# A change to a kernel

A Trainium2 kernel in raw Bass. Each change is traced through the code before it is run; then its result is given, and at the end why.

## The inputs

The reference program's inputs, by name, type and shape:

~~~text
L0_attn_x: float32 [2, 1024, 128]
L0_attn_Wq: float32 [128, 128]
L0_attn_Wk: float32 [128, 128]
L0_attn_Wv: float32 [128, 128]
L0_attn_Wo: float32 [128, 128]
L0_attn_Wd: float32 [1, 128]
L0_attn_bd: float32 [1]
L0_attn_out_scale: float32 [1]
L0_ffn_routers: float32 [4, 128, 16]
L0_ffn_W1: float32 [16, 128, 512]
L0_ffn_W2: float32 [16, 512, 128]
L1_attn_W_ctrl: float32 [128, 864]
L1_attn_b_ctrl: float32 [864]
L1_attn_W_block: float32 [64, 2, 2]
L1_attn_qconv_w: float32 [128, 4]
L1_attn_kconv_w: float32 [128, 4]
L1_attn_vconv_w: float32 [128, 4]
L1_attn_rms_m_w: float32 [8]
L1_attn_rms_v_w: float32 [128]
L1_attn_W_out: float32 [256, 128]
L1_attn_b_out: float32 [128]
L1_ffn_router_w: float32 [8, 128]
L1_ffn_router_b: float32 [8]
L1_ffn_expert_w: float32 [8, 128, 128]
L1_ffn_expert_b: float32 [8, 128]
~~~

## The kernel

This version passes the check below. Parts that the changes do not touch are left out, as marked.

~~~python
import math
import concourse.bass as bass
from concourse import mybir
from contextlib import ExitStack
F32 = mybir.dt.float32
BF16 = mybir.dt.bfloat16
I32 = mybir.dt.int32
ALU = mybir.AluOpType
ACT = mybir.ActivationFunctionType
AX_X = mybir.AxisListType.X
def build(nc, ins, out):
    x_in = ins["L0_attn_x"]
    B, S, D = x_in.shape
    P = 128
    N = B * S
    NT = N // P
    TB = S // P
    routers, W1, W2 = ins["L0_ffn_routers"], ins["L0_ffn_W1"], ins["L0_ffn_W2"]
    L, _, E = routers.shape
# ... lines 20 to 23 left out
    G = 4
    NG = NT // G
# ... lines 26 to 28 left out
    E1 = ins["L1_ffn_expert_w"].shape[0]
    HD = ins["L1_attn_rms_m_w"].shape[0]
    H = D // HD
    K = ins["L1_attn_qconv_w"].shape[1]
    NCTRL = ins["L1_attn_W_ctrl"].shape[1]
    sizes = [D, D // 2, D, D, D, D, H, H, D]
    OFF = [sum(sizes[:n]) for n in range(len(sizes) + 1)]
    HS = 2
    HP = H // HS
    DP = D // HS
    CH = P // HS
    C = N // CH
    NC = S // C
    CB = 512 // C
    SB = 512 // DP
    XN = 2 * HD * HP * HD
    QR = 4
    JP = P // DP
    CG = 4
    NCG = NC // CG
    VL = 16
    VC = S // VL
# ... lines 51 to 62 stand in the diff
    y_dram = nc.dram_tensor("results", [N + NS * P, D], F32, kind="Internal")
    with ExitStack() as ctx:
        def sb(name, shape, dt=F32):
            return ctx.enter_context(nc.sbuf_tensor(name, shape, dt))
        def sem(name):
            return ctx.enter_context(nc.semaphore(name))
        PS = ctx.enter_context(nc.psum_tensor("PS", [P, 8, 512], F32))
# ... lines 70 to 73 left out
        xcur = xrow[:, :, 0:D]
        xT = sb("xT", [P, N])
# ... lines 76 to 79 left out
        vtok = sb("vtok", [P, NT, D])
# ... lines 81 to 83 left out
        ident = sb("ident", [P, P])
# ... lines 85 to 88 left out
        after = sb("after", [P, P])
# ... lines 90 to 101 left out
        stat = sb("stat", [P, 3, NT])
# ... lines 103 to 131 left out
        wc = sb("wc", [P, NCTRL])
# ... lines 133 to 135 left out
        rw1 = sb("rw1", [P, E1])
        rb1 = sb("rb1", [P, E1])
        taps = sb("taps", [P, 3, K])
        cosb = sb("cosb", [P, S])
        plane_tmp = sb("plane_tmp", [P, S])
        cbias = sb("cbias", [P, 3])
        pbias = sb("pbias", [P, 5])
# ... lines 143 to 146 left out
        nwblk = sb("nwblk", [P, 4])
# ... lines 148 to 153 left out
        headsel = sb("headsel", [P, H])
# ... lines 155 to 157 left out
        perm = sb("perm", [P, P])
        seqmean = sb("seqmean", [P, B])
        eps_col = sb("eps_col", [P, 1])
        eps_kq = sb("eps_kq", [P, 1])
# ... lines 162 to 164 left out
        nstd = wraw[:, :, :].rearrange("p n d -> p (n d)").rearrange("p (n m) -> p n m", n=2)
# ... lines 166 to 170 left out
        mpair = scratch[:, 6 * VC:6 * VC + 4 * VP].rearrange("p (r i c) -> p r i c", r=2, i=2)
        zpair = scratch[:, 8 * VC:8 * VC + 2 * VP].rearrange("p (r c) -> p r c", r=2)
        yodd = scratch[:, 9 * VC:9 * VC + 2 * VP].rearrange("p (r c) -> p r c", r=2)
        y0 = sb("y0", [P, 2, VC])
        lg1 = tcmpbuf[:, :].rearrange("p (n t e) -> p n t e", n=4, e=E1)
        sel = selbuf[:, :].rearrange("p (t e) -> p t e", t=NT)
        rev1 = rev[:, E - E1:E]
        U = 2 * S
# ... lines 179 to 185 stand in the diff
        cos_part = (plane_tmp[:, :], angp, W1s[:, 7 * S:8 * S], cosp)
        mpl = slotbuf[:, :].rearrange("p (r i t) -> p r i t", r=2, i=2)
        zneg = hbuf[:, :].rearrange("p (r t) -> p r t", r=2)
        Mt = mpl.rearrange("p r i (t c) -> p r i t c", t=VL)
        Zt = zneg.rearrange("p r (t c) -> p r t c", t=VL)
        Kc = qT[:, :].rearrange("p (t h i) -> p t h i", t=C, h=HP)
        Qc = kT[:, :].rearrange("p (t h i) -> p t h i", t=C, h=HP)
        Vc = vtok[:, :, :].rearrange("p t d -> p (t d)").rearrange("p (t h i) -> p t h i", t=C, h=HP)
# ... lines 194 to 204 left out
        QT0 = u[2][:, 0:HD * CH].rearrange("p (q m c) -> p q m c", q=HS, c=CH)
# ... lines 206 to 220 left out
        selT = abraw[:, :, :].rearrange("p t h -> p (t h)")
        def part_rows(q):
            return slice(q * DP, (q + 1) * DP)
# ... lines 224 to 234 left out
        layer_x = sem("layer_x")
        xt_tr = sem("xt_tr")
        xt_ready = sem("xt_ready")
# ... lines 238 to 245 left out
        ld_tok = [sem(f"ld_tok{g}") for g in range(NG)]
# ... lines 247 to 261 left out
        centred = sem("centred")
        squared = sem("squared")
        ln_var = sem("ln_var")
        ln_std = sem("ln_std")
# ... lines 266 to 279 left out
        pads = sem("pads")
        xstate0 = sem("xstate0")
        pa_mm = sem("pa_mm")
        pa_ev = sem("pa_ev")
        pd_mm = sem("pd_mm")
# ... lines 285 to 290 stand in the diff
        sincos = sem("sincos")
        cos_ready = sem("cos_ready")
        prod_ready = sem("prod_ready")
        len_ready = sem("len_ready")
# ... lines 295 to 302 left out
        rT_ev = sem("rT_ev")
# ... lines 304 to 313 left out
        y1_ev = sem("y1_ev")
# ... lines 315 to 318 left out
        vec_done = sem("vec_done")
# ... lines 320 to 338 left out
        oinv_tr = sem("oinv_tr")
        m_ready = sem("m_ready")
        out_mm = sem("out_mm")
# ... lines 342 to 349 stand in the diff
        PI_DOWN = 3.1415925
        ROUND = 1.5 * 2 ** 23
        y_tiles = y_dram[0:N, :].rearrange("(t p) d -> p t d", p=P)
# ... lines 353 to 358 left out
        def _(sp):
# ... lines 360 to 375 left out
            def load(dst, src):
                sp.dma_start(dst, src).then_inc(ld_l1, 16)
# ... lines 378 to 434 left out
        def _(pool):
            seq = [0]
            def step(ins_):
                seq[0] += 1
                ins_.then_inc(pool_seq, 1)
                pool.wait_ge(pool_seq, seq[0])
# ... lines 441 to 515 left out
            pool.memset(pre[:, 2, :, 0:K - 1], 0.0).then_inc(pads, 1)
            pool.wait_ge(xt_tr, NG * (L + 1))
# ... lines 518 to 520 left out
            def vec_join(m, z, m0, z0, m_out, z_out, n, op):
                for r in range(2):
                    seq[0] += 1
                    pool.tensor_tensor(vprod[:, r, :, :, 0:n], m[:, r, :, :].unsqueeze(2).to_broadcast([P, 2, 2, n]),
                                       m0, ALU.mult).then_inc(pool_seq, 1)
                step(pool.tensor_tensor(yprod[:, :, :, 0:n], m, z0.unsqueeze(1).to_broadcast([P, 2, 2, n]), ALU.mult))
                seq[0] += 1
                pool.tensor_tensor(m_out, vprod[:, :, 0, :, 0:n], vprod[:, :, 1, :, 0:n], ALU.add).then_inc(pool_seq, 1)
                step(pool.tensor_tensor(ysum[:, :, 0:n], yprod[:, :, 0, 0:n], yprod[:, :, 1, 0:n], ALU.add))
                return pool.tensor_tensor(z_out, ysum[:, :, 0:n], z, op)
# ... lines 531 to 552 stand in the diff
                    pool.wait_ge(rT_mm, t - QR + 1)
                pool.tensor_tensor(qX[t % QR], X[(t + 1) % 2], Qc[:, t, :, :].unsqueeze(1).to_broadcast([P, 2 * HD, HP, HD]),
                                   ALU.mult).then_inc(r_ready, 1)
                if t < 4:
# ... lines 557 to 559 left out
                    else:
                        pool.tensor_tensor(zneg[:, r, :], zneg[:, r, :], swt[:, r, :], ALU.mult).then_inc(planes_ready, 1)
# ... lines 562 to 576 stand in the diff
                for b in range(B):
                    pool.wait_ge(s_ready[b], CG * (g + 1) - 1)
                    c0 = b * NC + g * CG
                    pool.tensor_tensor(BDS[:, g % 2, b, :, :].rearrange("p c (j h) -> p (c j) h", h=HP),
                                       Sall[:, c0:c0 + CG, :].rearrange("p c j -> p (c j)").unsqueeze(2).to_broadcast([P, CG * HD, HP]),
                                       headin[:, :].unsqueeze(1).to_broadcast([P, CG * HD, HP]),
                                       ALU.mult).then_inc(bds_ready, 1)
        @block.vector
        def _(dve):
            seq = [0]
            def step(ins_):
                seq[0] += 1
                ins_.then_inc(dve_seq, 1)
                dve.wait_ge(dve_seq, seq[0])
            def norm_mean(n, g):
                tt = slice(g * G, (g + 1) * G)
                if n == 0:
                    dve.wait_ge(ld_x[g], 16)
                else:
                    dve.wait_ge(ld_tok[g], 16 * L)
# ... lines 597 to 600 left out
                dve.tensor_tensor(xcur[:, tt, :], xres[:, tt, :], stat[:, 0, tt].unsqueeze(2).to_broadcast([P, G, D]),
                                  ALU.subtract).then_inc(centred, 1)
            def norm_var(n, g):
                tt = slice(g * G, (g + 1) * G)
                dve.wait_ge(squared, n * NG + g + 1)
                step(dve.tensor_reduce(stat[:, 1, tt], xT[:, g * 512:(g + 1) * 512].rearrange("p (t d) -> p t d", t=G),
                                       AX_X, ALU.add))
                dve.tensor_scalar(stat[:, 1, tt], stat[:, 1, tt], 1.0 / D, 1e-5, ALU.mult, ALU.add).then_inc(ln_var, 1)
            def norm_scale(n, g):
                tt = slice(g * G, (g + 1) * G)
                dve.wait_ge(ln_std, n * NG + g + 1)
                step(dve.reciprocal(stat[:, 1, tt], stat[:, 2, tt]))
                dve.tensor_tensor(xcur[:, tt, :], xcur[:, tt, :], stat[:, 1, tt].unsqueeze(2).to_broadcast([P, G, D]),
                                  ALU.mult).then_inc(layer_x, 1)
            def layernorm(n):
                for g in range(NG + 2):
                    if g < NG:
                        norm_mean(n, g)
                    if 1 <= g <= NG:
                        norm_var(n, g - 1)
                    if g >= 2:
                        norm_scale(n, g - 2)
                dve.wait_ge(layer_x, (n + 1) * NG)
# ... lines 624 to 724 left out
            for l in range(L):
# ... lines 726 to 729 left out
                if l == 0:
                    dve.wait_ge(dec_sig, 1)
                    dve.tensor_scalar(ldec[:, 1, :], ldec[:, 1, :], 1e-8, None, ALU.add).then_inc(dec_eps, 1)
# ... lines 733 to 745 left out
            layernorm(1)
            job = [3]
            def bank():
                dve.wait_ge(pd_mm, job[0] + 1)
# ... lines 750 to 759 stand in the diff
                    if j < K - 1:
                        step(c)
# ... lines 762 to 802 stand in the diff
            step(dve.tensor_reduce(first[:, :], lg1[:, 3, :, :], AX_X, ALU.max))
            step(dve.tensor_tensor(lg1[:, 0, :, :], lg1[:, 3, :, :], first[:, :].unsqueeze(2).to_broadcast([P, NT, E1]),
                                   ALU.is_equal))
            dve.wait_ge(ex1, 1)
            step(dve.tensor_reduce(esum[:, :], lg1[:, 2, :, :], AX_X, ALU.add))
            step(dve.reciprocal(wprob[:, :], esum[:, :]))
# ... lines 809 to 813 left out
            dve.wait_ge(pa_ev, V_EV)
            SUM_AT = [(C // NT * G) * (g + 1) + 4 for g in range(NG - 1)]
            def expert_sum(g):
                tt = slice(g * G, (g + 1) * G)
                dve.wait_ge(ysum_mm, (g + 1) * G)
                dve.tensor_tensor(xres[:, tt, :], xres[:, tt, :], PS[:, 6 + g % 2, :].rearrange("p (t d) -> p t d", t=G),
                                  ALU.add).then_inc(ysum_ev, 1)
# ... lines 821 to 913 left out
            def reads(n):
                half = ORDER[n]
                dve.wait_ge(corr_mm, B * (NC // 2 if half % 2 == 0 else NC))
                src = PS[:, half, :].rearrange("p (c t) -> p c t", t=C)
                cc = slice(half * (CH // NG), (half + 1) * (CH // NG))
                dve.tensor_tensor(oT[:, half * 512:(half + 1) * 512].rearrange("p (c t) -> p c t", t=C), src,
                                  olocT[:, :, cc].rearrange("p t c -> p c t"), ALU.add).then_inc(o_ready, 1)
            def lengths(n):
                half = ORDER[n]
                dve.wait_ge(ostd_ready, n + 1)
                dve.reciprocal(oinv[:, half * G * H:(half + 1) * G * H],
                               ostd[:, half * G * H:(half + 1) * G * H]).then_inc(oinv_ready, 1)
# ... lines 926 to 932 left out
            def result(n):
                half = ORDER[n]
                tt = slice(half * G, (half + 1) * G)
# ... lines 936 to 941 left out
                dve.tensor_tensor(xres[:, tt, :], xres[:, tt, :], xcur[:, tt, :], ALU.add).then_inc(x3_ready, 1)
# ... lines 943 to 951 left out
            lengths(3)
# ... lines 953 to 955 left out
            normed(3)
            result(2)
# ... lines 958 to 978 stand in the diff
                    bank = PS[:, 5 + n % 3, :]
                    if n < 2 * NG:
                        dst = (qT, kT)[n // NG][:, (n % NG) * 512:(n % NG + 1) * 512]
                    else:
                        g = n - 2 * NG
                        dst = vtok[:, g * G:(g + 1) * G, :].rearrange("p t d -> p (t d)")
                    act.activation(dst, bank, ACT.Copy).then_inc(qkv_ready, 1)
            def attention(b):
                for j in reversed(range(TB)):
# ... lines 988 to 991 left out
                    act.activation(wdec[:, n % 2, 0:w], dist[:, S - w:S], ACT.Exp,
                                   scale=ldec[:, 2, b * TB + j:b * TB + j + 1]).then_inc(decay_w, 1)
                act.wait_ge(ret_mm, (b + 1) * TB)
                for h in range(S // 512):
                    if b:
                        act.wait_ge(proj_mm, b * (TB // G))
                    act.activation(retT[:, h * 512:(h + 1) * 512], PS[:, 4 + h, :], ACT.Copy).then_inc(ret_ev, 1)
            def tile_act(l, i, c):
                k = i * R + c
                at = l * NS
                if 1 <= c <= NS:
# ... lines 1003 to 1005 left out
                    act.activation(hTs[:, (c - 1) % 2, :], PS[:, 2 + (c - 1) % 2, :], ACT.Silu).then_inc(h_act, 1)
                if c >= 2:
# ... lines 1008 to 1010 left out
                    if c >= R + 2:
                        act.wait_ge(y_put[r], passed(l, i, c - 2 - R) * 16)
# ... lines 1013 to 1019 stand in the diff
                    act.wait_ge(dec_eps, 1)
                    act.activation(ldec[:, 1, :], ldec[:, 0, :], ACT.Sigmoid).then_inc(dec_sig, 1)
# ... lines 1022 to 1028 left out
                    tile_act(l, 0, k)
                with act.Fori(0, (NS - PRE) // R) as i:
                    for n in range(R):
# ... lines 1032 to 1098 stand in the diff
                act.wait_ge(rT_mm, G * (g + 1))
                tt = slice(g * G, (g + 1) * G)
                bank = PS[:, g % 4, :].rearrange("p (t q c) -> p q t c", t=G, q=HS)
                for n, dst in enumerate((qeffT, olocT)):
                    for q in range(HS):
                        o = act.activation(dst[part_rows(q), tt, :], bank[part_rows(n), q, :, :], ACT.Copy)
                o.then_inc(rT_ev, 1)
            act.wait_ge(ab_ready, 1)
            act.wait_ge(xstate0, 1)
            def expert_scale(n):
# ... lines 1109 to 1113 left out
                for e in range(n % 2 * (E1 // 2), (n % 2 + 1) * (E1 // 2)):
                    o = act.activation(scaled[:, t % 2, e, :], PS[:, 4 + e // 4, e % 4 * D:(e % 4 + 1) * D], ACT.Copy,
                                       scale=sel[:, t, e:e + 1])
                if n % 2:
                    o.then_inc(y1_ev, 1)
            for t in range(C):
# ... lines 1120 to 1127 left out
                if 2 <= t < 2 + NG:
                    g = t - 2
                    act.wait_ge(gate_mm, g + 1)
                    act.activation(gate[:, g * G:(g + 1) * G, :].rearrange("p t d -> p (t d)"), PS[:, 7, :],
                                   ACT.Sigmoid).then_inc(gate_ev, 1)
                expert_scale(t)
            act.wait_ge(trans_mm, 1)
            act.activation(QT0.rearrange("p q m c -> p m q c"), PS[:, 6, :].rearrange("p (m q c) -> p m q c", q=HS, c=CH),
# ... lines 1136 to 1142 stand in the diff
            act.activation(QT.rearrange("p (m j) c -> p j m c", j=JP), PS[:, 0, :].rearrange("p (j m c) -> p j m c", j=JP, c=CH),
# ... lines 1144 to 1150 stand in the diff
                act.wait_ge(vinv_ready, 1)
                g = ORDER[half]
                for t in range(g * G, (g + 1) * G):
                    o = act.activation(vproj[:, t, :], PS[:, 6 + half % 2, t % G * D:(t % G + 1) * D],
                                       ACT.Copy, scale=vinv[:, t:t + 1])
                o.then_inc(vp_ev, 1)
            for g in range(1, NCG):
                if g >= 2:
                    for b in range(B):
                        act.wait_ge(scan_mm[b], CG * (g - 1) - 1)
# ... lines 1161 to 1164 left out
                if g == VSQ_G:
                    for r in range(2):
                        act.wait_ge(v_ready, r + 1)
                        act.activation(vsq[:, r, :], vT[:, r, :], ACT.Square).then_inc(vsq_ready, 1)
# ... lines 1169 to 1176 stand in the diff
                act.activation(osq[:, half * 512:(half + 1) * 512], oT[:, half * 512:(half + 1) * 512],
                               ACT.Square).then_inc(osq_ready, 1)
            def roots(n):
                half = ORDER[n]
                act.wait_ge(oms_mm, n + 1)
                act.activation(ostd[:, half * G * H:(half + 1) * G * H], PS[:, 4 + n % 2, 0:G * H], ACT.Sqrt,
                               bias=eps_col[:, 0:1]).then_inc(ostd_ready, 1)
            def spread(n):
                half = ORDER[n]
                act.wait_ge(oinv_ready, n + 1)
                act.activation(oinvx[:, half * 512:(half + 1) * 512].rearrange("p (n j h) -> p n j h", j=HD, h=HP),
                               oinv[:, half * G * H:(half + 1) * G * H].rearrange("p (n h) -> p n h", h=HP)
                               .unsqueeze(2).to_broadcast([P, G * HS, HD, HP]), ACT.Copy).then_inc(oinvx_ready, 1)
# ... lines 1190 to 1197 left out
            squares(3)
            spread(2)
            roots(3)
# ... lines 1201 to 1217 stand in the diff
                for t in range(NT):
                    if t % G == 0:
                        pe.wait_ge(xt_ready, l * NG + t // G + 1)
                    m = pe.matmul(PS[:, 2, t * ne:(t + 1) * ne], xT[:, t * P:(t + 1) * P], rhs, start=True, stop=True)
# ... lines 1222 to 1233 left out
            def qkv():
                pe.wait_ge(w_ready, 1)
                for n in range(3 * NG):
                    if n >= 3:
                        pe.wait_ge(qkv_ready, n - 2)
                    bank = PS[:, 5 + n % 3, :]
# ... lines 1240 to 1283 left out
            def prepare():
                pe.wait_ge(ld_l1, LD_L1)
                pe.wait_ge(pos_ready, B + 1)
                for n in range(2):
                    for e in range(4):
                        m = pe.transpose(PS[:, 6 + n, e * D:(e + 1) * D], ew_raw[:, n * 4 + e, :], ident[:, :])
                    m.then_inc(pd_mm, 1)
                pe.wait_ge(diag_ready, HS)
                pe.wait_ge(pd_ev, 1)
                pe.matmul(PS[:, 6, 0:1], wmrow16[0:1, :, :, :].rearrange("p q i h -> p (q i h)"), ident[0:1, 0:1],
                          start=True, stop=True).then_inc(pd_mm, 1)
                pe.wait_ge(pd_ev, 3)
            def tile_mm(l, i, c):
                k = i * R + c
                at = l * NS
                if c < NS:
                    pe.wait_ge(ld_tile[c % R], passed(l, i, c) * 16)
                    pe.transpose(PS[:, c % 2, 0:P], xring[:, c % R, 0:D], ident[:, :]).then_inc(x_tr, 1)
# ... lines 1302 to 1309 left out
                if c >= 2:
# ... lines 1311 to 1315 left out
                    for f in range(FC):
                        m = pe.matmul(PS[:, 4 + n, 0:D], hTs[:, n, f * P:(f + 1) * P], w2st[:, n, f * D:(f + 1) * D],
                                      start=(f == 0), stop=(f == FC - 1))
# ... lines 1319 to 1325 stand in the diff
                        m = pe.transpose(PS[:, 5, n * P:(n + 1) * P], wraw[:, n, :], ident[:, :])
                    m.then_inc(w_tr, 1)
                logits(l)
# ... lines 1329 to 1337 left out
                    tile_mm(l, 0, k)
                with pe.Fori(0, (NS - PRE) // R) as i:
                    for n in range(R):
# ... lines 1341 to 1350 stand in the diff
                aj[0] += 1
                if n >= 4:
                    pe.wait_ge(pa_ev, n - 3)
                return PS[:, 2 + n % 4, :]
            def dbank():
                n = dj[0]
                dj[0] += 1
                pe.wait_ge(pd_ev, n - 1)
                return PS[:, 6 + n % 2, :]
            def plane(first_col, stride):
                for h in range(S // 512):
                    o = abank()
                    for b in range(B):
# ... lines 1364 to 1394 stand in the diff
                for q in range(HS):
# ... lines 1396 to 1416 stand in the diff
                m = pe.transpose(o[:, g * P:(g + 1) * P], sel[:, g * G:(g + 1) * G, :].rearrange("p t e -> p (t e)"),
                                 ident[:, :])
            m.then_inc(pa_mm, 1)
            pe.wait_ge(pa_ev, PA_ALL)
            pe.wait_ge(pd_ev, dj[0])
            def experts(t):
                if t:
                    pe.wait_ge(y1_ev, t)
# ... lines 1425 to 1428 left out
            def expert_sum(t):
                pe.wait_ge(y1_ev, t + 1)
                g, n = t // G, t % G
                if n == 0 and g >= 2:
                    pe.wait_ge(ysum_ev, g - 1)
                if n == 0 and g == 1:
                    pe.wait_ge(gate_ev, NG)
                for e in range(E1):
                    m = pe.matmul(PS[:, 6 + g % 2, n * D:(n + 1) * D], ident[:, :], scaled[:, t % 2, e, :], start=(e == 0), stop=(e == E1 - 1))
                m.then_inc(ysum_mm, 1)
            def transitions():
                pe.wait_ge(x_new, C)
                x = X[C % 2]
                pe.wait_ge(ysum_ev, NG - 1)
                for m in range(HD // JP):
# ... lines 1444 to 1462 stand in the diff
                if t % G == 0 and g >= 4:
                    pe.wait_ge(rT_ev, g - 3)
                pe.wait_ge(r_ready, t + 1)
                for i in range(HD):
                    m = pe.matmul(PS[:, g % 4, (t % G) * P:(t % G + 1) * P],
                                  qX[t % QR].rearrange("p c h i -> p (c h) i")[:, :, i], ident[:, :],
                                  start=(i == 0), stop=(i == HD - 1))
                m.then_inc(rT_mm, 1)
            experts(0)
            for t in range(C):
                if t < NG:
                    if t:
                        pe.wait_ge(gate_ev, t)
                    for n in range(G):
                        tt = t * G + n
                        pe.matmul(PS[:, 7, n * D:(n + 1) * D], xT[:, tt * P:(tt + 1) * P], wc[:, OFF[8]:OFF[9]],
                                  start=True, stop=False)
# ... lines 1480 to 1493 stand in the diff
                    pe.wait_ge(rT_ev, C // G)
                pe.matmul(PS[:, g, :], selT[:, g * P:(g + 1) * P], ebias.rearrange("p t o -> p (t o)"),
                          start=True, stop=True).then_inc(eb_mm, 1)
            def correct(b, c):
                g = c // CG
# ... lines 1499 to 1517 left out
            def vec_proj(n):
                if n == 0:
                    pe.wait_ge(vstd_ready, 1)
                if n >= 2:
                    pe.wait_ge(vp_ev, n - 1)
                b = n % 2
                half = slice(b * 64, (b + 1) * 64)
                for t in range(G):
                    tb = ORDER[n] % 2 * G + t
                    for r in range(2):
                        m = pe.matmul(PS[:, 6 + b, t * D:(t + 1) * D], vT[half, r, tb * P:(tb + 1) * P], wo_v[half, r, :],
                                      start=(r == 0), stop=(r == 1))
                m.then_inc(vp_mm, 1)
# ... lines 1531 to 1622 left out
~~~

## The check

Each version is built for the chip and then run in the instruction-level simulator with its race detector on. The run must end, and the outputs must be finite and agree with the reference within bounds. A version can fail by a data race, a semaphore race, a deadlock, NaN or inf, wrong values, a read of memory that it has not written, or a refusal by the build. The simulator fills memory that was never written with NaN and refuses most reads of bytes that still belong to an earlier tile.

## Change 1, to the kernel above

~~~diff
--- before.py
+++ after.py
@@ -51,12 +51,17 @@
     VP = VC // 2
     ORDER = (0, 2, 1, 3)
     BIAS_AT = range(1, 1 + NG)
-    VEARLY, VSTART, VPER = 12, 1, 3
+    VEARLY, VSTART, VPER = 12, 1, 2
+    BK_AT = 3
+    VSTEPS = C - 8
     VODD = VSTART + -(-(VP - 1 - VEARLY) // VPER)
     VFINAL = VODD + 1
     VSUM, VINV = VFINAL + 10, VFINAL + 12
     VPROJ = VINV + 1
-    CTRL_EV, LEN_EV = (6, 10, 14), (19, 24)
+    U_EV = 3 * NG + 3 * 2
+    C_EV = U_EV + NG + 2 * 2
+    V_EV = C_EV + 2 * NG
+    PA_ALL = V_EV + 1
     assert B * NC * HS == P and B * (D // 2) == P and OFF[-1] == NCTRL and VPROJ + NG < NC
     assert D == P and (NS - PRE) % R == 0 and PRE > R
     xs_dram = [nc.dram_tensor(f"sorted_x{l}", [NS * P, XW], F32, kind="Internal") for l in range(L)]
@@ -179,7 +184,7 @@
         u = [W1s[:, n * U:(n + 1) * U] for n in range(4)] + [W2s[:, n * U:(n + 1) * U] for n in range(4)]
         pre = W1s[:, 0:3 * B * (K - 1 + S)].rearrange("p (n b t) -> p n b t", n=3, b=B)
         post = [u[4], u[5], u[6]]
-        sqb = u[7]
+        squares_of = (u[7], vtok[:, :, :].rearrange("p t d -> p (t d)"))
         u0p, u1p = swt[:, 0, :], swt[:, 1, :]
         angp, kp, cosp = retT[:, :], dist[:, :], cosb[:, :]
         sinp = kp
@@ -285,6 +290,9 @@
         pd_ev = sem("pd_ev")
         ab_ready = sem("ab_ready")
         sq_ready = sem("sq_ready")
+        tap_ready = sem("tap_ready")
+        len2_ready = sem("len2_ready")
+        unit_ready = sem("unit_ready")
         conv_done = sem("conv_done")
         post_ready = sem("post_ready")
         ang_red = sem("ang_red")
@@ -342,8 +350,6 @@
         x3_ready = sem("x3_ready")
         block = ctx.enter_context(nc.Block())
         LD_L1 = 16 * (4 + 2 * 3 + 6 * B + HS * HD + 2 * HS + 3)
-        V_EV = 3 * NG + 5 * 2 + 2 + NG
-        PA_ALL = 3 * NG + 5 * 2 + 2 + NG + 1
         TWO_PI = 2 * math.pi
         TWO_PI_HI = 6.28125
         TWO_PI_LO = TWO_PI - TWO_PI_HI
@@ -531,22 +537,29 @@
             def vec_step(t):
                 step(vec_join(Mt[:, :, :, t, :], Zt[:, :, t, :], Mt[:, :, :, t - 1, :], Zt[:, :, t - 1, :],
                               Mt[:, :, :, t, :], Zt[:, :, t, :], VC, ALU.subtract))
+            def squared_lengths(n):
+                pool.wait_ge(sq_ready, NG * (n + 1))
+                sq = squares_of[n].rearrange("p (m i) -> p m i", i=HD)
+                step(pool.tensor_tensor(sq[:, :, 0:4], sq[:, :, 0:4], sq[:, :, 4:8], ALU.add))
+                step(pool.tensor_tensor(sq[:, :, 0:2], sq[:, :, 0:2], sq[:, :, 2:4], ALU.add))
+                pool.tensor_tensor(nstd[:, n, :], sq[:, :, 0], sq[:, :, 1], ALU.add).then_inc(len2_ready, 1)
+            squared_lengths(0)
             pool.wait_ge(sincos, 2)
             step(pool.tensor_tensor(cosp, cosp, cosp, ALU.mult))
             pool.tensor_scalar(cosp, cosp, -2.0, 1.0, ALU.mult, ALU.add).then_inc(cos_ready, 1)
+            squared_lengths(1)
             for n in range(4):
-                if n == 3:
-                    pool.wait_ge(pd_ev, 5 + NG)
+                if n == BK_AT:
+                    pool.wait_ge(unit_ready, 1)
                     pool.wait_ge(ab_ready, 1)
                     pool.tensor_tensor(bKc, Kc, ab[:, :, HP:2 * HP].unsqueeze(3).to_broadcast([P, C, HP, HD]),
                                        ALU.mult).then_inc(bk_ready, 1)
                 r, i = n % 2, n // 2
-                pool.wait_ge(prod_ready, 2 * (n + 1))
-                pool.wait_ge(pa_ev, LEN_EV[0] - 1)
-                step(pool.tensor_tensor(mpl[:, r, i, :], mpl[:, r, i, :], cos_part[n], ALU.add))
+                pool.wait_ge(prod_ready, n + 1)
+                pool.wait_ge(pa_ev, U_EV)
                 step(pool.tensor_tensor(mpl[:, r, i, :], mpl[:, r, i, :], (u0p, u1p)[r], ALU.mult))
-            pool.wait_ge(pa_ev, LEN_EV[1] - 1)
-            pool.wait_ge(pd_ev, 5 + 2 * NG)
+            pool.wait_ge(pa_ev, C_EV)
+            pool.wait_ge(unit_ready, 2)
             for t in range(C):
                 pool.wait_ge(x_new, t + 1)
                 if t >= QR:
@@ -562,15 +575,16 @@
                         pool.wait_ge(planes_ready, r + 1)
                     if t == 3:
                         step(pool.tensor_scalar(Zt[:, :, 0, :], Zt[:, :, 0, :], -1.0, None, ALU.mult))
-                else:
-                    for v in range(1 + (t - 4) * (VL - 1) // (C - 4), 1 + (t - 3) * (VL - 1) // (C - 4)):
+                elif t < 4 + VSTEPS:
+                    for v in range(1 + (t - 4) * (VL - 1) // VSTEPS, 1 + (t - 3) * (VL - 1) // VSTEPS):
                         vec_step(v)
+                elif t == 4 + VSTEPS:
+                    m, z = Mt[:, :, :, VL - 1, :], Zt[:, :, VL - 1, :]
+                    vec_join(m[:, :, :, 1::2], z[:, :, 1::2], m[:, :, :, 0::2], z[:, :, 0::2], mpair, zpair, VP,
+                             ALU.add).then_inc(vec_done, 1)
             pool.wait_ge(r_ready, C)
             step(pool.memset(Sall[:, 0:1, :], 0.0))
             pool.memset(Sall[:, NC:NC + 1, :], 0.0).then_inc(s0_ready, 1)
-            m, z = Mt[:, :, :, VL - 1, :], Zt[:, :, VL - 1, :]
-            vec_join(m[:, :, :, 1::2], z[:, :, 1::2], m[:, :, :, 0::2], z[:, :, 0::2], mpair, zpair, VP,
-                     ALU.add).then_inc(vec_done, 1)
             for g in range(NCG - 1):
                 if g >= 2:
                     pool.wait_ge(corr_mm, B * CG * (g - 1))
@@ -750,10 +764,8 @@
                 job[0] += 1
                 return PS[:, 6 + (job[0] - 1) % 2, :]
             def conv(n):
-                dve.wait_ge(pa_ev, CTRL_EV[n])
-                dve.wait_ge(pads, 1)
+                dve.wait_ge(tap_ready, n + 1)
                 o = post[n].rearrange("p (b t) -> p b t", b=B)
-                step(dve.tensor_scalar(o, pre[:, n, :, 0:S], taps[:, n, 0:1], None, ALU.mult))
                 for j in range(1, K):
                     c = dve.scalar_tensor_tensor(out=o, in0=pre[:, n, :, j:j + S], scalar=taps[:, n, j:j + 1], in1=o,
                                                  op0=ALU.mult, op1=ALU.add)
@@ -762,41 +774,38 @@
                 c.then_inc(conv_done, 1)
                 dve.wait_ge(conv_done, n + 1)
             def unit(n, dst):
-                for g in range(NG):
-                    inv = nstd[:, n, g * SB * HP:(g + 1) * SB * HP]
-                    dve.tensor_tensor(dst[:, g * SB:(g + 1) * SB, :, :].rearrange("p t h i -> p (t h) i"),
-                                      bank().rearrange("p (m i) -> p m i", i=HD),
-                                      inv.unsqueeze(2).to_broadcast([P, SB * HP, HD]), ALU.mult).then_inc(pd_ev, 1)
-                dve.wait_ge(pd_ev, job[0])
-            dve.wait_ge(pa_ev, 2)
+                dve.wait_ge(len_ready, n + 1)
+                step(dve.reciprocal(nstd[:, n, :], nstd[:, n, :]))
+                v = dst.rearrange("p t h i -> p (t h) i")
+                dve.tensor_tensor(v, v, nstd[:, n, :].unsqueeze(2).to_broadcast([P, C * HP, HD]), ALU.mult).then_inc(unit_ready, 1)
+                dve.wait_ge(unit_ready, n + 1)
+            conv(0)
+            conv(1)
+            dve.wait_ge(pa_ev, 3 * NG + 2)
             step(dve.tensor_scalar(kp, angp, 1.0 / TWO_PI, ROUND, ALU.mult, ALU.add))
             step(dve.tensor_scalar(kp, kp, ROUND, None, ALU.subtract))
             step(dve.scalar_tensor_tensor(out=angp, in0=kp, scalar=-TWO_PI_HI, in1=angp, op0=ALU.mult, op1=ALU.add))
             step(dve.scalar_tensor_tensor(out=angp, in0=kp, scalar=-TWO_PI_LO, in1=angp, op0=ALU.mult, op1=ALU.add))
             dve.tensor_scalar(angp, angp, PI_DOWN, -PI_DOWN, ALU.min, ALU.max).then_inc(ang_red, 1)
-            conv(0)
+            dve.tensor_tensor(lg1[:, 0, :, :], bank()[:, 0:NT * E1].rearrange("p (t e) -> p t e", t=NT),
+                              rb1[:, :].unsqueeze(1).to_broadcast([P, NT, E1]), ALU.add).then_inc(pd_ev, 1)
             dve.tensor_tensor(abraw[:, :, :], bank().rearrange("p (t h) -> p t h", t=C),
                               abbias[:, :].unsqueeze(1).to_broadcast([P, C, 2 * HP]), ALU.add).then_inc(pd_ev, 1)
-            dve.tensor_tensor(lg1[:, 0, :, :], bank()[:, 0:NT * E1].rearrange("p (t e) -> p t e", t=NT),
-                              rb1[:, :].unsqueeze(1).to_broadcast([P, NT, E1]), ALU.add).then_inc(pd_ev, 1)
             dve.wait_ge(pd_ev, job[0])
             step(dve.tensor_reduce(mx[:, :], lg1[:, 0, :, :], AX_X, ALU.max))
             dve.tensor_tensor(lg1[:, 1, :, :], lg1[:, 0, :, :], mx[:, :].unsqueeze(2).to_broadcast([P, NT, E1]),
                               ALU.subtract).then_inc(sh1, 1)
             dve.wait_ge(sh1, 1)
-            conv(1)
+            conv(2)
             dve.wait_ge(cos_ready, 1)
             for n in range(4):
                 r, i = n % 2, n // 2
                 a, w = wblk[:, 2 * i:2 * i + 1], wblk[:, 2 * i + 1:2 * i + 2]
-                dve.tensor_scalar(mpl[:, r, i, :], sinp, a if r else nwblk[:, 2 * i + 1:2 * i + 2], None,
-                                  ALU.mult).then_inc(prod_ready, 1)
-                dve.tensor_scalar(cos_part[n], cosp, w if r else a, None, ALU.mult).then_inc(prod_ready, 1)
-            conv(2)
-            for n, dst in enumerate((Kc, Qc)):
-                dve.wait_ge(len_ready, 1)
-                step(dve.reciprocal(nstd[:, n, :], nstd[:, n, :]))
-                unit(n, dst)
+                step(dve.tensor_scalar(cos_part[n], cosp, w if r else a, None, ALU.mult))
+                dve.scalar_tensor_tensor(out=mpl[:, r, i, :], in0=sinp, scalar=a if r else nwblk[:, 2 * i + 1:2 * i + 2],
+                                         in1=cos_part[n], op0=ALU.mult, op1=ALU.add).then_inc(prod_ready, 1)
+            unit(0, Kc)
+            unit(1, Qc)
             step(dve.scalar_tensor_tensor(out=lg1[:, 3, :, :], in0=lg1[:, 1, :, :], scalar=0.0,
                                           in1=rev1.unsqueeze(1).to_broadcast([P, NT, E1]),
                                           op0=ALU.is_ge, op1=ALU.mult))
@@ -958,21 +967,22 @@
             result(3)
         @block.scalar
         def _(act):
-            def layernorm(n):
-                for g in range(NG + 1):
-                    if g < NG:
-                        act.wait_ge(centred, n * NG + g + 1)
-                        act.activation(xT[:, g * 512:(g + 1) * 512].rearrange("p (t d) -> p t d", t=G),
-                                       xcur[:, g * G:(g + 1) * G, :], ACT.Square).then_inc(squared, 1)
-                    if g:
-                        tt = slice((g - 1) * G, g * G)
-                        act.wait_ge(ln_var, n * NG + g)
-                        act.activation(stat[:, 2, tt], stat[:, 1, tt], ACT.Sqrt).then_inc(ln_std, 1)
-            layernorm(0)
-            def tokens_T(l):
-                for g in range(NG):
-                    act.wait_ge(xt_tr, l * NG + g + 1)
-                    act.activation(xT[:, g * 512:(g + 1) * 512], PS[:, g % 2, :], ACT.Copy).then_inc(xt_ready, 1)
+            def norm_squares(n, g):
+                act.wait_ge(centred, n * NG + g + 1)
+                act.activation(xT[:, g * 512:(g + 1) * 512].rearrange("p (t d) -> p t d", t=G),
+                               xcur[:, g * G:(g + 1) * G, :], ACT.Square).then_inc(squared, 1)
+            def norm_roots(n, g):
+                tt = slice(g * G, (g + 1) * G)
+                act.wait_ge(ln_var, n * NG + g + 1)
+                act.activation(stat[:, 2, tt], stat[:, 1, tt], ACT.Sqrt).then_inc(ln_std, 1)
+            def tokens_T(l, g):
+                act.wait_ge(xt_tr, l * NG + g + 1)
+                act.activation(xT[:, g * 512:(g + 1) * 512], PS[:, g % 2, :], ACT.Copy).then_inc(xt_ready, 1)
+            for g in range(NG + 1):
+                if g < NG:
+                    norm_squares(0, g)
+                if g:
+                    norm_roots(0, g - 1)
             def qkv():
                 for n in range(3 * NG):
                     act.wait_ge(qkv_mm, n + 1)
@@ -1013,7 +1023,8 @@
                     act.activation(yring[:, r, :], PS[:, 4 + c % 2, 0:D], ACT.Copy,
                                    scale=slot_w[:, r:r + 1]).then_inc(y_ev, 1)
             for l in range(L):
-                tokens_T(l)
+                for g in range(NG):
+                    tokens_T(l, g)
                 act.wait_ge(shifted, l + 1)
                 act.activation(ex[:, :, :], sh[:, :, :], ACT.Exp).then_inc(exp_done, 1)
                 if l == 0:
@@ -1032,67 +1043,73 @@
                         tile_act(l, i, PRE + n)
                 for k in range(NS, NS + 2):
                     tile_act(l, 0, k)
-            layernorm(1)
-            tokens_T(L)
             job = [0]
-            def evac(dst, func, **more):
+            def bank():
                 act.wait_ge(pa_mm, job[0] + 1)
-                act.activation(dst, PS[:, 2 + job[0] % 4, :], func, **more).then_inc(pa_ev, 1)
                 job[0] += 1
+                return PS[:, 2 + (job[0] - 1) % 4, :]
             def plane(n, dst, func):
                 by_chunk = dst.rearrange("p (t c) -> p c t", t=VL)
                 for h in range(S // 512):
-                    act.wait_ge(pa_mm, job[0] + 1)
-                    act.activation(by_chunk[:, h * 512 // VL:(h + 1) * 512 // VL, :],
-                                   PS[:, 2 + job[0] % 4, :].rearrange("p (c t) -> p c t", t=VL), func,
-                                   bias=pbias[:, n:n + 1]).then_inc(pa_ev, 1)
-                    job[0] += 1
-            def ctrl(n):
-                for b in range(B):
-                    for h in range(S // 512):
-                        a = K - 1 + h * 512
-                        evac(pre[:, n, b, a:a + 512], ACT.Identity, bias=cbias[:, n:n + 1])
+                    act.activation(by_chunk[:, h * 512 // VL:(h + 1) * 512 // VL, :], bank().rearrange("p (c t) -> p c t", t=VL),
+                                   func, bias=pbias[:, n:n + 1]).then_inc(pa_ev, 1)
+            def ctrl(n, g):
+                b, a = g // (S // 512), K - 1 + g % (S // 512) * 512
+                act.activation(pre[:, n, b, a:a + 512], bank(), ACT.Identity, bias=cbias[:, n:n + 1]).then_inc(pa_ev, 1)
+            def first_tap(n):
+                act.wait_ge(pads, 1)
+                act.activation(post[n].rearrange("p (b t) -> p b t", b=B), pre[:, n, :, 0:S], ACT.Copy,
+                               scale=taps[:, n, 0:1]).then_inc(tap_ready, 1)
             def silu(n):
                 act.wait_ge(conv_done, n + 1)
                 act.activation(post[n], post[n], ACT.Silu).then_inc(post_ready, 1)
-                act.wait_ge(post_ready, n + 1)
-            def square(n):
-                if n:
-                    act.wait_ge(pa_mm, LEN_EV[0])
-                act.activation(sqb, post[n], ACT.Square).then_inc(sq_ready, 1)
-            def length2(n):
-                act.wait_ge(pa_mm, job[0] + 1)
-                act.activation(nstd[:, n, :], PS[:, 2 + job[0] % 4, 0:C * HP], ACT.Copy).then_inc(pa_ev, 1)
-                job[0] += 1
+            def chunked(n, dst):
+                for g in range(NG):
+                    o = bank()
+                    act.activation(squares_of[n][:, g * 512:(g + 1) * 512], o, ACT.Square).then_inc(sq_ready, 1)
+                    act.activation(dst[:, g * SB:(g + 1) * SB, :, :].rearrange("p t h i -> p (t h i)"), o, ACT.Copy).then_inc(pa_ev, 1)
+            def lengths(n):
+                act.wait_ge(len2_ready, n + 1)
+                act.activation(nstd[:, n, :], nstd[:, n, :], ACT.Sqrt, bias=eps_kq[:, 0:1]).then_inc(len_ready, 1)
+            for g in range(NG + 3):
+                if g < NG:
+                    norm_squares(1, g)
+                if 1 <= g <= NG:
+                    norm_roots(1, g - 1)
+                if g >= 3:
+                    tokens_T(L, g - 3)
+                    ctrl(0, g - 3)
+                    ctrl(1, g - 3)
+            act.wait_ge(pa_ev, job[0])
+            first_tap(0)
+            first_tap(1)
+            for g in range(NG):
+                ctrl(2, g)
             plane(4, angp, ACT.Identity)
-            ctrl(0)
-            ctrl(1)
-            ctrl(2)
+            act.wait_ge(pa_ev, job[0])
+            first_tap(2)
+            plane(0, u0p, ACT.Sigmoid)
+            plane(1, u1p, ACT.Sigmoid)
+            silu(0)
+            silu(1)
+            chunked(0, Kc)
+            plane(2, zneg[:, 0, :], ACT.Silu)
+            plane(3, zneg[:, 1, :], ACT.Silu)
             act.wait_ge(ang_red, 1)
             act.activation(cosp, angp, ACT.Sin, scale=0.5).then_inc(sincos, 1)
             act.activation(sinp, angp, ACT.Sin).then_inc(sincos, 1)
-            plane(0, u0p, ACT.Sigmoid)
-            plane(1, u1p, ACT.Sigmoid)
-            act.wait_ge(pd_ev, 4)
+            chunked(1, Qc)
+            silu(2)
+            act.wait_ge(pd_ev, 5)
             act.activation(ab[:, :, :], abraw[:, :, :], ACT.Sigmoid).then_inc(ab_ready, 1)
-            silu(0)
-            square(0)
-            length2(0)
-            silu(1)
-            square(1)
-            plane(2, zneg[:, 0, :], ACT.Silu)
-            plane(3, zneg[:, 1, :], ACT.Silu)
-            length2(1)
-            act.wait_ge(pa_ev, job[0])
-            act.activation(nstd, nstd, ACT.Sqrt, bias=eps_kq[:, 0:1]).then_inc(len_ready, 1)
-            silu(2)
+            lengths(0)
+            lengths(1)
             act.wait_ge(sh1, 1)
             act.activation(lg1[:, 2, :, :], lg1[:, 1, :, :], ACT.Exp).then_inc(ex1, 1)
             for g in range(NG):
-                evac(Vc[:, g * SB:(g + 1) * SB, :, :].rearrange("p t h i -> p (t h i)"), ACT.Copy)
+                act.activation(Vc[:, g * SB:(g + 1) * SB, :, :].rearrange("p t h i -> p (t h i)"), bank(), ACT.Copy).then_inc(pa_ev, 1)
             act.wait_ge(ab_ready, 1)
-            evac(selT, ACT.Copy)
-            act.wait_ge(conv_done, 3)
+            act.activation(selT, bank(), ACT.Copy).then_inc(pa_ev, 1)
             def reads_evac(g):
                 if g == 0:
                     act.wait_ge(planes_ready, 1)
@@ -1136,7 +1153,7 @@
                            ACT.Copy).then_inc(trans_ev, 1)
             for n in range(2):
                 act.wait_ge(trans_mm, 2 + n)
-                bank = PS[:, 4 + n, :].rearrange("p (i q c) -> p q i c", q=HS, c=CH)
+                bank = PS[:, 1 + n, :].rearrange("p (i q c) -> p q i c", q=HS, c=CH)
                 for q in range(HS):
                     act.activation(PT[part_rows(q), 4 * n:4 * n + 4, :], bank[part_rows(0), q, :, :], ACT.Copy).then_inc(trans_ev, 1)
             act.wait_ge(trans_mm, 4)
@@ -1144,7 +1161,7 @@
                            ACT.Copy).then_inc(trans_ev, 1)
             reads_evac(C // G - 1)
             act.wait_ge(trans_ev, 6)
-            VSQ_G = min(NCG - 1, -(-(VFINAL + 8) // CG) + 1)
+            VSQ_G = NCG - 1 - NG // 2
             PTb = PT.rearrange("p i (b c) -> p b c i", b=B)
             def vec_proj(half):
                 act.wait_ge(vp_mm, half + 1)
@@ -1169,8 +1186,10 @@
                     act.wait_ge(vms_mm, 1)
                     act.activation(vstd[:, :], PS[:, 6, 0:NT].rearrange("p (t b) -> p b t", b=B), ACT.Sqrt,
                                    bias=eps_col[:, 0:1]).then_inc(vstd_ready, 1)
-            for n in range(NG):
-                vec_proj(n)
+                elif g > VSQ_G:
+                    half = 2 * (g - VSQ_G - 1)
+                    vec_proj(half)
+                    vec_proj(half + 1)
             def squares(n):
                 half = ORDER[n]
                 act.wait_ge(o_ready, n + 1)
@@ -1201,17 +1220,16 @@
             spread(3)
         @block.tensor
         def _(pe):
-            def tokens_T(l):
-                for g in range(NG):
-                    if l % L == 0:
-                        pe.wait_ge(layer_x, l // L * NG + g + 1)
-                    else:
-                        pe.wait_ge(ld_tok[g], 16 * l)
-                    if g >= 2:
-                        pe.wait_ge(xt_ready, l * NG + g - 1)
-                    for t in range(G):
-                        m = pe.transpose(PS[:, g % 2, t * P:(t + 1) * P], xcur[:, g * G + t, :], ident[:, :])
-                    m.then_inc(xt_tr, 1)
+            def tokens_T(l, g):
+                if l % L == 0:
+                    pe.wait_ge(layer_x, l // L * NG + g + 1)
+                else:
+                    pe.wait_ge(ld_tok[g], 16 * l)
+                if g >= 2:
+                    pe.wait_ge(xt_ready, l * NG + g - 1)
+                for t in range(G):
+                    m = pe.transpose(PS[:, g % 2, t * P:(t + 1) * P], xcur[:, g * G + t, :], ident[:, :])
+                m.then_inc(xt_tr, 1)
             def logits(l):
                 ne = E + 1 if l == 0 else E
                 rhs = rw0[:, :] if l == 0 else rw[:, l, :]
@@ -1319,7 +1337,8 @@
                     m.then_inc(y_mm, 1)
             pe.wait_ge(consts, 1)
             for l in range(L):
-                tokens_T(l)
+                for g in range(NG):
+                    tokens_T(l, g)
                 if l == 0:
                     pe.wait_ge(ld_small, 16 * 9)
                     for n in range(4):
@@ -1341,10 +1360,7 @@
                         tile_mm(l, i, PRE + n)
                 for k in range(NS, NS + 2):
                     tile_mm(l, 0, k)
-            tokens_T(L)
-            pe.wait_ge(xt_ready, NG * (L + 1))
             pe.wait_ge(diag_ready, HS + 1)
-            pe.wait_ge(pads, 1)
             aj, dj = [0], [3]
             def abank():
                 n = aj[0]
@@ -1364,31 +1380,34 @@
                         m = pe.matmul(o[b * 64:(b + 1) * 64, :], wc[:, first_col:first_col + 63 * stride + 1:stride],
                                       xT[:, b * S + h * 512:b * S + (h + 1) * 512], start=True, stop=True)
                     m.then_inc(pa_mm, 1)
-            def ctrl(part):
-                for g in range(NG):
-                    pe.matmul(abank(), wc[:, OFF[part]:OFF[part + 1]], xT[:, g * 512:(g + 1) * 512],
-                              start=True, stop=True).then_inc(pa_mm, 1)
+            def ctrl(part, g):
+                pe.matmul(abank(), wc[:, OFF[part]:OFF[part + 1]], xT[:, g * 512:(g + 1) * 512],
+                          start=True, stop=True).then_inc(pa_mm, 1)
             def by_step(v, t):
                 return v.rearrange("p (c t) -> p t c", t=C)[:, t, :]
-            def sumsq(n):
-                o = abank()
-                pe.wait_ge(sq_ready, n + 1)
-                for t in range(C):
-                    for q in range(HS):
-                        m = pe.matmul(o[part_rows(q), t * HP:(t + 1) * HP], by_step(sqb, t), headsel[:, q * HP:(q + 1) * HP],
-                                      start=True, stop=True)
-                m.then_inc(pa_mm, 1)
-            def chunks(v, bank, done):
+            def chunks(n):
+                pe.wait_ge(post_ready, n + 1)
                 for g in range(NG):
-                    o = bank()
+                    o = abank()
                     for t in range(SB):
                         for q in range(HS):
-                            m = pe.matmul(o[part_rows(q), t * DP:(t + 1) * DP], by_step(v, g * SB + t)[part_rows(q), :],
+                            m = pe.matmul(o[part_rows(q), t * DP:(t + 1) * DP], by_step(post[n], g * SB + t)[part_rows(q), :],
                                           ident[part_rows(q), part_rows(q)], start=True, stop=True)
-                    m.then_inc(done, 1)
+                    m.then_inc(pa_mm, 1)
+            o = dbank()
+            for g in range(NG):
+                tokens_T(L, g)
+                pe.wait_ge(xt_ready, NG * L + g + 1)
+                ctrl(4, g)
+                ctrl(3, g)
+                for t in range(g * G, (g + 1) * G):
+                    m = pe.matmul(o[:, t * E1:(t + 1) * E1], xT[:, t * P:(t + 1) * P], rw1[:, :], start=True, stop=True)
+            m.then_inc(pd_mm, 1)
+            for g in range(NG):
+                ctrl(5, g)
             plane(OFF[1], 1)
-            ctrl(4)
-            ctrl(3)
+            plane(OFF[0], 2)
+            plane(OFF[0] + 1, 2)
             o = dbank()
             w_ab = wc[:, OFF[6]:OFF[8]].rearrange("p (n q h) -> p q n h", n=2, q=HS)
             for t in range(C):
@@ -1396,21 +1415,11 @@
                     m = pe.matmul(o[part_rows(q), t * 2 * HP:(t + 1) * 2 * HP], by_step(xT[:, :], t), w_ab[:, q, :, :],
                                   start=True, stop=True)
             m.then_inc(pd_mm, 1)
-            o = dbank()
-            for t in range(NT):
-                m = pe.matmul(o[:, t * E1:(t + 1) * E1], xT[:, t * P:(t + 1) * P], rw1[:, :], start=True, stop=True)
-            m.then_inc(pd_mm, 1)
-            ctrl(5)
-            plane(OFF[0], 2)
-            plane(OFF[0] + 1, 2)
-            sumsq(0)
+            chunks(0)
             plane(OFF[2], 2)
             plane(OFF[2] + 1, 2)
-            sumsq(1)
-            chunks(post[0], dbank, pd_mm)
-            chunks(post[1], dbank, pd_mm)
-            pe.wait_ge(post_ready, 3)
-            chunks(post[2], abank, pa_mm)
+            chunks(1)
+            chunks(2)
             o = abank()
             pe.wait_ge(sel_ready, 1)
             for g in range(NG):
@@ -1444,19 +1453,19 @@
                     o = pe.transpose(PS[:, 6, m * P:(m + 1) * P],
                                      x[:, HD + m * JP:HD + (m + 1) * JP, :, :].rearrange("p j h i -> p (j h i)"), ident[:, :])
                 o.then_inc(trans_mm, 1)
-                pe.wait_ge(y1_ev, NT)
+                pe.wait_ge(rT_ev, C // G - 1)
                 for n in range(2):
                     for i in range(4):
-                        o = pe.transpose(PS[part_rows(0), 4 + n, i * P:(i + 1) * P],
+                        o = pe.transpose(PS[part_rows(0), 1 + n, i * P:(i + 1) * P],
                                          x.rearrange("p c h i -> p (c h) i")[:, 0:DP, n * 4 + i], ident[:, :])
                     o.then_inc(trans_mm, 1)
+                expert_sum(NT - 1)
                 pe.wait_ge(trans_ev, 1)
-                pe.wait_ge(rT_ev, C // G - 3)
                 for q in range(HS):
                     for j in range(JP):
                         cols = slice(j * 512 // JP, (j + 1) * 512 // JP)
-                        o = pe.matmul(PS[part_rows(q), 0, cols], perm[:, j * DP:(j + 1) * DP], QT0[:, q, :, :].rearrange("p m c -> p (m c)"),
-                                      start=True, stop=True)
+                        o = pe.matmul(PS[part_rows(q), 0, cols], perm[:, j * DP:(j + 1) * DP],
+                                      QT0[:, q, :, :].rearrange("p m c -> p (m c)"), start=True, stop=True)
                 o.then_inc(trans_mm, 1)
             def reads(t):
                 g = t // G
@@ -1480,14 +1489,13 @@
                         m = pe.matmul(PS[:, 7, n * D:(n + 1) * D], ones_row[0:1, :], ogbias[0:1, :],
                                       start=False, stop=True)
                     m.then_inc(gate_mm, 1)
-                if t == C - 1:
-                    transitions()
-                reads(t)
                 if t % 2 and t < C - 1:
                     experts(t // 2 + 1)
                 if t % 2 == 0 and t:
                     expert_sum(t // 2 - 1)
-            expert_sum(NT - 1)
+                if t == C - 1:
+                    transitions()
+                reads(t)
             def expert_bias(g):
                 if g == 0:
                     pe.wait_ge(ld_ebias, 16 * G)
~~~

### Trace

1. Hunks in order.
 - Constants: `VPER` 2, `BK_AT`, `VSTEPS`, `U_EV`, `C_EV`, `V_EV`, `PA_ALL`.
 - `squares_of`: u[7] and the flat `vtok`. New semaphores `tap_ready`, `len2_ready`, `unit_ready`.
 - Pool: squared lengths into `nstd`, one multiply per plane, the last `vec_join` moved to t == 4 + VSTEPS.
 - DVE: first tap removed, `unit` in place in Kc/Qc, order of angle, logits and convs, fused plane product.
 - ACT: layernorm, `tokens_T` and `ctrl` interleaved per group; `first_tap`, `chunked`, `lengths`; PT from banks 1 and 2; `VSQ_G`; `vec_proj` inside the loop.
 - PE: `tokens_T` per group, new bank order, `sumsq` gone, `transitions` on banks 1 and 2, experts before `reads`.

2. Sizes. `B * (D // 2) == P` gives B=2; ORDER has four halves, so NG=4, NT=16, N=2048, S=1024. C=32, NC=32, NCG=8. The slices 0:4 and 4:8 need HD=8, so HP=8 and DP=64, SB=8. U_EV=18, C_EV=26, V_EV=34, PA_ALL=35. VODD=1+10=11, VFINAL=12, VSUM=22, VINV=24, VPROJ=25; 29 < 32 keeps the assert.

3. Does PE's bank order match ACT's? PE: four pairs ctrl(4), ctrl(3) (8), ctrl(5) (12), angle plane (14), OFF[0] planes (18), chunks(0) (22), OFF[2] planes (26), chunks(1) (30), chunks(2) (34), selT (35). ACT: ctrl 0/1 pairs, ctrl 2, plane 4, planes 0 and 1, chunked(0), planes 2 and 3, chunked(1), Vc, selT. Identical, and the constants 14, 18, 26, 34 and 35 name the right events.

4. First use of banks 2 to 5: n < 4 has no wait in `abank`, and the wait for all `xt_ready` went. PE still waits `xt_ready, NG * L + g + 1` before ctrl(4, g); ACT reaches that copy after its last `tile_act`, and ScalarE is strict FIFO. At g=2, n=4 waits `pa_ev` 1; at g=3, n=7 waits 4. All are earlier ACT evacuations.

5. Per-group layernorm. ACT g=3: square 3 (centred 8), root 2, then `tokens_T(L,0)`. DVE reaches centring 3 after scale 0, which needs root 0 from ACT g=1. Transpose 0 needs only scale 0. ACT g=4 needs variance 3, which DVE reaches after scale 1 (root 1). No cycle. Does the copy into xT overwrite squares still being reduced? `norm_roots(1, g)` waits `ln_var` before `tokens_T(L, g)`, so that reduction has ended.

6. `pe.wait_ge(diag_ready, HS + 1)` now precedes the last transposes. If its increment followed Pool's `pool.wait_ge(xt_tr, NG * (L + 1))`, that would be a cycle. The increment is in omitted lines; nothing printed puts it there. Left open.

7. Pads and taps. The removed PE wait on `pads` is replaced by ACT's in `first_tap`; ctrl writes columns from K-1, the pad columns lie below. `act.wait_ge(pa_ev, job[0])` is 8 before taps 0 and 1, and 14 before tap 2, so `pre` is complete. DVE `conv(n)` waits `tap_ready` n+1, which ACT alone increments. Post is then updated in place with `step` between taps, and `silu` waits `conv_done`.

8. The d banks. PE n=3 is bank 7 (logits), n=4 is bank 6 (ab) after `pd_ev` 3. DVE's job=3 reads bank 7 first as logits, then bank 6. ACT waits 5, PE waits dj=5. Each logits column group is a single start matmul, so clearing bits over the bank loses nothing.

9. Lengths. `chunked` writes 512 squares and then copies the same bank; `pa_ev` sits on the later Copy, so FIFO covers Square before PE reuses the bank. Pool waits `sq_ready` 4 and 8; three halvings 8→4→2→1 sum HD elements, with a wait between them, and write 256 values of `nstd[:, n, :]`, the size that C*HP gave before. Operands are SBUF, legal on GpSimd. Could the squares in `vtok` be overwritten by Vc? ACT runs `lengths(1)`, waiting `len2_ready` 2, before the Vc copies; that increment is on the last read.

10. Does `unit(0, Kc)` see all four copies? The last Copy follows the last Square, so `sq_ready` alone would not prove it, but `len_ready` is on a later ACT instruction and the FIFO puts it after the Copy. Pool's bKc waits `unit_ready` 1.

11. Cycle check of that stretch. ACT silu(0) needs conv(0); Sin needs `ang_red`, which DVE gives after convs 0 and 1 and `pa_ev` 14. Pool: lengths 0, then sincos, cos, lengths 1. DVE does conv(2) before waiting `cos_ready`, so ACT silu(2) can pass. PE chunks(2) waits silu(2), after chunked(1) is evacuated. Every wait points backward.

12. Planes. DVE forms `cos_part[n]`, steps, then fuses sin times scale. cos_part[1] is `angp`, free once `cos_ready` implies both Sins; cos_part[3] is `cosp` in place, last. Pool multiplies after `prod_ready` n+1 and `pa_ev` 18. Result equals the old product plus sum.

13. Pool scan. t=4: v from 1 to 1 + 15//24, empty; t=16 gives v=8; t=27 ends at 16. So v covers 1..15, and t=28 joins the last row after the `step` of v=15. `vec_done` has one increment.

14. Transitions. PT uses banks 1 and 2, last used by groups 5 and 6; `rT_ev` 7 says groups 0..6 are evacuated, bank 0 (group 4) included. Group 7 is in bank 3. ACT's order trans_mm 1, 2, 3, 4 and trans_ev 1+4+1=6 fits. `reads_evac(C // G - 1)` comes after those ACT reads, so `rT_ev` 8 also protects banks 0 to 2 from `expert_bias`. `expert_sum(NT - 1)` goes to bank 7 and needs `y1_ev` 16, which ACT gives in its t loop before `trans_mm`.

15. Experts before reads. At odd t PE waits `y1_ev` t//2+1, ACT's own trip t, before `reads(t)`. Would ACT's trip t wait for `reads(t)`? The evacuations sit in omitted lines, yet group 7's is explicit after the loop, which suggests group g is evacuated at a trip past 4g+3. DVE's sums at 12, 20 and 28 need PE trips 8, 16 and 24. No printed cycle.

16. Vector projection. VSQ_G = 8-1-2 = 5. ACT has written group 5 (chunks 20..23) before waiting `v_ready`, about step VFINAL+8=20 by the old formula, and `vms_mm` near VSUM=22. At g=6, VINV=24 and projections 25, 26 are in group 6; at g=7, 27 and 28. All fit, narrowly; PE's `vp_ev, n - 1` is met in order.

17. Names: `def bank()` in the ACT body is rebound by `bank = PS[:, 1 + n, :]`; the last call, for selT, comes earlier, so no call hits an AP.

18. Weighing. No printed line gives a fault. The riskiest new access is the in-place Kc update after ACT's copies, closed by `dve.wait_ge(len_ready, n + 1)`. The residue is hidden: `diag_ready`'s producer and the late projection schedule, both of which would show as a hang. The forecast is a pass.

Verdict before the run: it passes the check (chance of passing: 77 in 100).

### Result

The version passed the check.

## Why change 1 passed

A near version deadlocked:

~~~text
DeadlockException: Deadlock detected!
simulate(): machine quiescent with 45 timeline(s) still parked — deadlock:
  core 0 I-1334: parked on SemWait { wait: SyncWait { sync_type: semaphore, id: 176, ant_name: Some("pd_ev"), wait_mode: sem_ge_imm, wait_value: Some(13), wait_reg: None }, receive_overhead_ns: 8 }
  core 0 I-3425: parked on SemWait { wait: SyncWait { sync_type: semaphore, id: 195, ant_name: Some("r_ready"), wait_mode: sem_ge_imm, wait_value: Some(1), wait_reg: None }, receive_overhead_ns: 7 }
[cut]
~~~

From that version to this one:

~~~diff
--- before.py
+++ after.py
@@ -561,5 +561,4 @@
             pool.wait_ge(pa_ev, C_EV)
             pool.wait_ge(unit_ready, 2)
-            pool.wait_ge(pd_ev, 5 + 2 * NG)
             for t in range(C):
                 pool.wait_ge(x_new, t + 1)
~~~

The place most easily broken is a wait left over from the old `unit`, which raised `pd_ev` once per group. Now `unit` rescales Kc and Qc in place and raises `unit_ready` once per call. The `pd_ev` count starts at 3 (`job = [3]`, `dj = [0], [3]`), and the logits and `abraw` additions bring it to 5. The printed code raises it no further.

Pool therefore waits on what `unit` raises now: `pool.wait_ge(unit_ready, 1)` before `bKc`, and `pool.wait_ge(unit_ready, 2)` before the scan. The other late waits, ACT's `pd_ev` 5, DVE's `job[0]` and PE's `dj[0]`, ask for 5 and are met.

The near version kept `pool.wait_ge(pd_ev, 5 + 2 * NG)`, which is 13. The message shows I-1334 parked on exactly that value; the instruction is likely Pool's, since that line is the only difference. I-3425 waits for `r_ready` 1, and Pool raises `r_ready` only inside the loop after that wait. In the kernel before the change the same wait was met: the old `unit` added 2 × 4 to 5.

The rule comes from the code and the message: a `wait_ge` above the total of all increments never ends.

On a chip. No chip run of this version is shown, and a pass in the simulator leaves that open.

The trace in hindsight. The forecast was right. Steps 8 and 10 come nearest to deciding it: step 8 ends the `pd_ev` count at 5, and step 10 ties `bKc` to `unit_ready`. There is a gap: the trace did not list the removed Pool waits on `pd_ev` (9 and 13), nor test the second `unit_ready` wait that replaces the one for 13; the near version kept that `pd_ev` wait right after it and hung there.

The pass settles step 6's open doubt about `diag_ready` and the narrow schedule of step 16, as far as the simulator goes. Step 6 was left open on omitted lines; steps 15 and 16 rested partly on left-out evacuation and Vector scheduling lines, with "suggests" and "about" marking the guess.

To carry over. When a change moves a producer from one semaphore to another, add up the increments that remain on the old one and compare that total with every wait still on it, on all engines.
